# Recurrent scan step: gate and candidate hand-offs between TensorE, ScalarE and VectorE split into separate semaphores, with the state product formed in two halves

A Trainium2 kernel in raw Bass, reviewed for correctness before it was run.

## The reference

~~~python
import numpy as np
import jax
import jax.numpy as jnp
def _softmax(x, axis=-1):
    return jax.nn.softmax(x, axis=axis)
def _gelu(x):
    return jax.nn.gelu(x, approximate=True)
def _silu(x):
    return jax.nn.silu(x)
def _sigmoid(x):
    return jax.nn.sigmoid(x)
def _layernorm(x, axis=-1, eps=1e-05):
    m = jnp.mean(x, axis=axis, keepdims=True)
    v = jnp.var(x, axis=axis, keepdims=True)
    return (x - m) / jnp.sqrt(v + eps)
def _scatter_add(tgt, idx, src, axis=0):
    return tgt.at[idx].add(src)
def _segment_sum(src, seg, n):
    return jax.ops.segment_sum(src, seg, n)
kernel_name = 'mk_cond_resid_d2_seqx_r8_2b165e'
def setup_inputs(seed: int=0):
    np.random.seed(seed)
    _w = jnp.asarray
    def _rec_inputs():
        import jax
        import jax.numpy as jnp
        _rk = jax.random.key(seed)
        x = -0.000125 + 0.9999 * jax.random.normal(jax.random.fold_in(_rk, 1), (8, 256, 128), jnp.float32)
        _lenS = 256 - jax.random.randint(jax.random.fold_in(_rk, 7), (8,), 0, max(1, 256 // 4) + 1, jnp.int32)
        _lenS2 = 256 - jax.random.randint(jax.random.fold_in(_rk, 8), (8,), 0, max(1, 256 // 4) + 1, jnp.int32)
        cond_1024 = -0.00493535 + 1.00056 * jax.random.normal(jax.random.fold_in(_rk, 11), (8, 128), jnp.float32)
        return (x, cond_1024)
    x, cond_1024 = _rec_inputs()
    def _L0_cond_setup():
        import jax, jax.numpy as jnp
        from jax import lax
        import numpy as np
        B, T, U = (64, 64, 128)
        key = jax.random.key(seed)
        k1, k2, k3 = jax.random.split(key, 3)
        x = jax.random.normal(k1, (B, T, U), dtype=jnp.float32)
        h0 = jax.random.normal(k2, (B, U), dtype=jnp.float32)
        limit = float(np.sqrt(6.0 / (2 * U + 2 * U)))
        weight = jax.random.uniform(k3, (2 * U, 2 * U), minval=-limit, maxval=limit, dtype=jnp.float32)
        bias = jnp.zeros((2 * U,), dtype=jnp.float32)
        return {'x': x, 'h0': h0, 'weight': weight, 'bias': bias}
    _L0_cond_all = _L0_cond_setup()
    _L0_cond_in = {k: v for k, v in _L0_cond_all.items() if k in ('weight', 'bias')}
    del _L0_cond_all
    def _L1_cond_setup():
        import math
        import jax, jax.numpy as jnp
        import numpy as np
        EPS = 1e-07
        MAX_TANH_ARG = 1.0 - 1e-05
        def _norm(x):
            return jnp.sqrt(jnp.sum(x * x, axis=-1, keepdims=True)).clip(EPS)
        def logmap0(x):
            n = _norm(x)
            return jnp.arctanh(jnp.clip(n, EPS, MAX_TANH_ARG)) * x / n
        def expmap0(v):
            n = _norm(v)
            return jnp.tanh(n) * v / n
        def mobius_add(x, y):
            x2 = jnp.sum(x * x, -1, keepdims=True)
            y2 = jnp.sum(y * y, -1, keepdims=True)
            xy = jnp.sum(x * y, -1, keepdims=True)
            num = (1 + 2 * xy + y2) * x + (1 - x2) * y
            den = (1 + 2 * xy + x2 * y2).clip(EPS)
            return num / den
        def plin(x, w, b):
            return expmap0(logmap0(x) @ w + b)
        def layer_norm(x, eps=1e-06):
            m = x.mean(-1, keepdims=True)
            v = ((x - m) ** 2).mean(-1, keepdims=True)
            return (x - m) / jnp.sqrt(v + eps)
        def _beta(a, b):
            return math.exp(math.lgamma(a) + math.lgamma(b) - math.lgamma(a + b))
        D, H, FF = (128, 16, 512)
        HD = D // H
        BETA_N = _beta(D / 2, 0.5)
        BETA_H = _beta(HD / 2, 0.5)
        def _to_heads(p):
            B, S, _ = p.shape
            t = logmap0(p).reshape(B, S, H, HD) * (BETA_H / BETA_N)
            return expmap0(jnp.transpose(t, (0, 2, 1, 3)))
        def _from_heads(ph):
            B, _, S, _ = ph.shape
            t = logmap0(ph) * (BETA_N / BETA_H)
            t = jnp.transpose(t, (0, 2, 1, 3)).reshape(B, S, D)
            return expmap0(t)
        key = jax.random.key(seed)
        ks = jax.random.split(key, 20)
        B, S = (4, 128)
        x = expmap0(0.02 * jax.random.normal(ks[0], (B, S, D), jnp.float32))
        t_emb = jax.random.normal(ks[1], (B, 1, D), jnp.float32)
        g = lambda k, sh: 0.02 * jax.random.normal(k, sh, jnp.float32)
        return {'x': x, 't_emb': t_emb, 'w_q': g(ks[2], (D, D)), 'b_q': jnp.zeros((D,), jnp.float32), 'w_k': g(ks[3], (D, D)), 'b_k': jnp.zeros((D,), jnp.float32), 'w_v': g(ks[4], (D, D)), 'b_v': jnp.zeros((D,), jnp.float32), 'w_o': g(ks[5], (D, D)), 'b_o': jnp.zeros((D,), jnp.float32), 'w_f1': g(ks[6], (D, FF)), 'b_f1': jnp.zeros((FF,), jnp.float32), 'w_f2': g(ks[7], (FF, D)), 'b_f2': jnp.zeros((D,), jnp.float32), 'w_ada': g(ks[8], (D, 6 * D)), 'b_ada': jnp.zeros((6 * D,), jnp.float32)}
    _L1_cond_all = _L1_cond_setup()
    _L1_cond_in = {k: v for k, v in _L1_cond_all.items() if k in ('w_q', 'b_q', 'w_k', 'b_k', 'w_v', 'b_v', 'w_o', 'b_o', 'w_f1', 'b_f1', 'w_f2', 'b_f2', 'w_ada', 'b_ada')}
    del _L1_cond_all
    return {'x': x, 'cond_1024': cond_1024, 'L0_cond_weight': _L0_cond_in['weight'], 'L0_cond_bias': _L0_cond_in['bias'], 'L1_cond_w_q': _L1_cond_in['w_q'], 'L1_cond_b_q': _L1_cond_in['b_q'], 'L1_cond_w_k': _L1_cond_in['w_k'], 'L1_cond_b_k': _L1_cond_in['b_k'], 'L1_cond_w_v': _L1_cond_in['w_v'], 'L1_cond_b_v': _L1_cond_in['b_v'], 'L1_cond_w_o': _L1_cond_in['w_o'], 'L1_cond_b_o': _L1_cond_in['b_o'], 'L1_cond_w_f1': _L1_cond_in['w_f1'], 'L1_cond_b_f1': _L1_cond_in['b_f1'], 'L1_cond_w_f2': _L1_cond_in['w_f2'], 'L1_cond_b_f2': _L1_cond_in['b_f2'], 'L1_cond_w_ada': _L1_cond_in['w_ada'], 'L1_cond_b_ada': _L1_cond_in['b_ada']}
def reference(x, cond_1024, L0_cond_weight, L0_cond_bias, L1_cond_w_q, L1_cond_b_q, L1_cond_w_k, L1_cond_b_k, L1_cond_w_v, L1_cond_b_v, L1_cond_w_o, L1_cond_b_o, L1_cond_w_f1, L1_cond_b_f1, L1_cond_w_f2, L1_cond_b_f2, L1_cond_w_ada, L1_cond_b_ada):
    import jax
    import jax.numpy as jnp
    def _L0_cond_ref(x, h0, weight, bias):
        import jax, jax.numpy as jnp
        from jax import lax
        import numpy as np
        B, T, U = (64, 64, 128)
        units = h0.shape[-1]
        def step(h, xt):
            cell_inputs = jnp.concatenate([xt, h], axis=-1)
            m = cell_inputs @ weight + bias
            g_act = m[:, :units]
            c_act = m[:, units:]
            c = jnp.tanh(c_act)
            g = jax.nn.sigmoid(g_act + 1.0)
            h_new = g * h + (1.0 - g) * c
            return (h_new, h_new)
        xs = jnp.swapaxes(x, 0, 1)
        _, ys = lax.scan(step, h0, xs)
        return jnp.swapaxes(ys, 0, 1)
    def _L1_cond_ref(x, t_emb, w_q, b_q, w_k, b_k, w_v, b_v, w_o, b_o, w_f1, b_f1, w_f2, b_f2, w_ada, b_ada):
        import math
        import jax, jax.numpy as jnp
        import numpy as np
        EPS = 1e-07
        MAX_TANH_ARG = 1.0 - 1e-05
        def _norm(x):
            return jnp.sqrt(jnp.sum(x * x, axis=-1, keepdims=True)).clip(EPS)
        def logmap0(x):
            n = _norm(x)
            return jnp.arctanh(jnp.clip(n, EPS, MAX_TANH_ARG)) * x / n
        def expmap0(v):
            n = _norm(v)
            return jnp.tanh(n) * v / n
        def mobius_add(x, y):
            x2 = jnp.sum(x * x, -1, keepdims=True)
            y2 = jnp.sum(y * y, -1, keepdims=True)
            xy = jnp.sum(x * y, -1, keepdims=True)
            num = (1 + 2 * xy + y2) * x + (1 - x2) * y
            den = (1 + 2 * xy + x2 * y2).clip(EPS)
            return num / den
        def plin(x, w, b):
            return expmap0(logmap0(x) @ w + b)
        def layer_norm(x, eps=1e-06):
            m = x.mean(-1, keepdims=True)
            v = ((x - m) ** 2).mean(-1, keepdims=True)
            return (x - m) / jnp.sqrt(v + eps)
        def _beta(a, b):
            return math.exp(math.lgamma(a) + math.lgamma(b) - math.lgamma(a + b))
        D, H, FF = (128, 16, 512)
        HD = D // H
        BETA_N = _beta(D / 2, 0.5)
        BETA_H = _beta(HD / 2, 0.5)
        def _to_heads(p):
            B, S, _ = p.shape
            t = logmap0(p).reshape(B, S, H, HD) * (BETA_H / BETA_N)
            return expmap0(jnp.transpose(t, (0, 2, 1, 3)))
        def _from_heads(ph):
            B, _, S, _ = ph.shape
            t = logmap0(ph) * (BETA_N / BETA_H)
            t = jnp.transpose(t, (0, 2, 1, 3)).reshape(B, S, D)
            return expmap0(t)
        ada = t_emb @ w_ada + b_ada
        sh_msa, sc_msa, g_msa, sh_mlp, sc_mlp, g_mlp = jnp.split(ada, 6, axis=-1)
        residual = x
        xn = layer_norm(logmap0(x))
        xm = expmap0(xn * (1 + sc_msa) + sh_msa)
        q = _to_heads(plin(xm, w_q, b_q))
        k = _to_heads(plin(xm, w_k, b_k))
        v = _to_heads(plin(xm, w_v, b_v))
        qt, kt, vt = (logmap0(q), logmap0(k), logmap0(v))
        scores = jnp.einsum('bhqd,bhkd->bhqk', qt, kt) / math.sqrt(HD)
        attn = jax.nn.softmax(scores, axis=-1)
        out_h = expmap0(jnp.einsum('bhqk,bhkd->bhqd', attn, vt))
        attn_out = plin(_from_heads(out_h), w_o, b_o)
        attn_t = g_msa * logmap0(attn_out)
        x = mobius_add(residual, expmap0(attn_t))
        residual = x
        xn = layer_norm(logmap0(x))
        xm = expmap0(xn * (1 + sc_mlp) + sh_mlp)
        ff = plin(plin(xm, w_f1, b_f1), w_f2, b_f2)
        ff_t = g_mlp * logmap0(ff)
        return mobius_add(residual, expmap0(ff_t))
    x = x + _L0_cond_ref(x, cond_1024, L0_cond_weight, L0_cond_bias)
    x = x + _L1_cond_ref(x, cond_1024[:, None, :], L1_cond_w_q, L1_cond_b_q, L1_cond_w_k, L1_cond_b_k, L1_cond_w_v, L1_cond_b_v, L1_cond_w_o, L1_cond_b_o, L1_cond_w_f1, L1_cond_b_f1, L1_cond_w_f2, L1_cond_b_f2, L1_cond_w_ada, L1_cond_b_ada)
    return x
_drawn_inputs = setup_inputs
def setup_inputs(seed=0):
    import zlib
    import numpy as np
    out = dict(_drawn_inputs(seed))
    spreads = {'L0_cond_bias': (0.0, 0.1),
     'L1_cond_b_q': (0.0, 0.8),
     'L1_cond_b_k': (0.0, 0.8),
     'L1_cond_b_v': (0.0, 0.31),
     'L1_cond_b_o': (0.0, 0.1),
     'L1_cond_b_f1': (0.0, 0.1),
     'L1_cond_b_f2': (0.0, 0.1),
     'L1_cond_b_ada': (0.0, 0.1)}
    factors = {'L1_cond_w_q': 8.0, 'L1_cond_w_k': 8.0, 'L1_cond_w_v': 4.733}
    for name, (base, spread) in spreads.items():
        noise = np.random.default_rng([zlib.crc32(name.encode()), seed]).standard_normal(out[name].shape)
        drawn = base * np.exp(spread * noise) if base else spread * noise
        out[name] = jnp.asarray(drawn.astype(out[name].dtype))
    for name, factor in factors.items():
        out[name] = (out[name] * factor).astype(out[name].dtype)
    return out
~~~

## The kernel before

This version passed the check below.

Parts that the change does not touch are left out, as marked.

~~~python
import math
from contextlib import ExitStack
import concourse.bass as bass
import numpy as np
from concourse import mybir
ALU = mybir.AluOpType
ACT = mybir.ActivationFunctionType
AX = mybir.AxisListType
F32 = mybir.dt.float32
F16 = mybir.dt.float16
I32 = mybir.dt.int32
P = 128
D = 128
NB = 8
STEPS = 256
CH = 64
FIRST = 16
NC = STEPS // CH
NJ = NB // 2
NT = NC * NJ
NH = 16
HD = D // NH
NI = 4
FF = 512
SW = 24
STACK = 32
VW = 32
VC = HD + 1
VP = 2 * VC
NG = NB * NI
QK0 = CH
QK1 = NC * CH
QK = QK0 + QK1
def _beta(a, b):
    return math.exp(math.lgamma(a) + math.lgamma(b) - math.lgamma(a + b))
MAXT = float(np.float32(1.0 - 1e-5))
M_CLIP = float(np.arctanh(np.float64(np.float32(1.0 - 1e-5))))
C_HEAD = _beta(HD / 2, 0.5) / _beta(D / 2, 0.5)
SCALE = 1.0 / math.sqrt(HD)
LN_EPS = 1e-6
EPS = 1e-7
ZS = 64.0
assert math.sqrt(NH) * M_CLIP / C_HEAD < M_CLIP
def batch_of(c, j, slot):
    return 2 * j + (slot ^ (c & 1))
def view(ap, *free):
    return bass.AP(ap.tensor, ap.offset, [list(ap.ap[0])] + [list(f) for f in free])
def tok_base(c):
    return CH * (c + 1)
TOK = dict(hcopy=0, transpose=1, resid=3, moments=5, norm=8, artanh=10, rho=17, xn=19, modulate=21,
# ... lines 51 to 53 left out
LAST = STEPS + 66
TAIL = dict(
# ... lines 56 to 59 left out
TAIL_LAST = dict(
# ... lines 61 to 64 left out
TAIL_BANKS = 3
PSUM_USERS = ("ot0", "ot1", "oT", "wo", "uT", "g", "t2", "gy")
# ... lines 67 to 73 left out
END = tail_base(NJ - 1) + 160
USES = sorted((tail_base(j) + t, j, u) for j in range(NJ) for u, t in psum_ticks(j))
TURN = {(j, u): n for n, (_, j, u) in enumerate(USES)}
# ... lines 77 to 88 left out
def diag_tick(g):
    return LAST + 5 * g
def diag_heads(g, half):
    return [(i, (i + g) % NI) for i in (2 * half, 2 * half + 1)]
def ugrnn_block_kernel(nc, x, cond, w0, b0, wq, bq, wk, bk, wv, bv, wo, bo, wf1, bf1, wf2, bf2, wada,
                       bada, out):
    ctx = ExitStack()
    with ctx:
        def sb(name, shape, dt=F32):
            return ctx.enter_context(nc.sbuf_tensor(name, shape, dt))
        def sem(name):
            return ctx.enter_context(nc.semaphore(name))
        ada_dram = nc.dram_tensor("ada_rows", [NB, 6 * D], F32, kind="Internal").ap()
# ... lines 102 to 146 left out
        NS = 44
# ... lines 148 to 159 left out
        KT = sb("KT", [P, 4, NB, 2, P], F16)
        QT = sb("QT", [P, NJ, 4, NC * P], F16)
        V = sb("V", [P, NB, 2, NH, VP])
        O = sb("O", [P, NJ, 2, NC * P])
# ... lines 164 to 173 left out
        T_O = tail_buffer(0, xT, 0)
        T_OT = tail_buffer(1, xT, 2)
        T_M = tail_buffer(2, flat_y, 0)
        T_X = tail_buffer(3, flat_y, 2)
        T_F = tail_buffer(4, flat_w, 0)
        T_R = tail_buffer(5, flat_e, 0)
        scr_a = sb("scr_a", [P, 4, D])
        zb = ctx.enter_context(nc.psum_tensor("zb", [P, 2, 2, 512], F32))
        tb = ctx.enter_context(nc.psum_tensor("tb", [P, 2, 512], F32))
        firsts = ctx.enter_context(nc.psum_tensor("firsts", [P, 2, 512], F32))
        sbk, ob = firsts[:, 0, :], firsts[:, 1, :]
        def z_bank(t, k):
            if t < FIRST:
                return (sbk, ob)[k]
            return zb[:, t // CH % 2, k, :]
        def xT_bank(c):
            return tb[:, 1, :] if c == 0 else sbk[:, :]
        def score_bank(g):
            part = GROUPS[g][0]
            if part == 0:
                return 0, sbk[:, :]
            return 1 + g % 2, zb[:, 0, g % 2, :]
        def diag_bank(i):
            return zb[:, i // 2, i % 2, 0:QK]
        def diag_o(b):
            return sbk[:, :]
        def tail_bank(j, user):
            return (tb[:, 0, :], tb[:, 1, :], ob[:, :])[TURN[j, user] % TAIL_BANKS]
        GROUPS = att_groups()
        load_scan, load_x0 = sem("load_scan"), sem("load_x0")
        load_x, load_rest = sem("load_x"), sem("load_rest")
        consts = sem("consts")
        consts16 = sem("consts16")
        pool_init = sem("pool_init")
        x_split, w_split = sem("x_split"), sem("w_split")
        condT_ps, condT_sb = sem("condT_ps"), sem("condT_sb")
        xT_ps, xT_sb = sem("xT_ps"), sem("xT_sb")
        hi_ready, lo_ready = sem("hi_ready"), sem("lo_ready")
        gate_z, cand_z = sem("gate_z"), sem("cand_z")
        products = sem("products")
        step_in = sem("step_in")
        ada_ps, ada_sb, ada_dr, mod_in = sem("ada_ps"), sem("ada_sb"), sem("ada_dr"), sem("mod_in")
        w1T_ps, w1T_sb, gw_ps, gw_sb = sem("w1T_ps"), sem("w1T_sb"), sem("gw_ps"), sem("gw_sb")
        beta_ps, beta_sb = sem("beta_ps"), sem("beta_sb")
        bo_split = sem("bo_split")
        h_copied, h_transposed = sem("h_copied"), sem("h_transposed")
        dve_done, act_done, pool_done = sem("dve_done"), sem("act_done"), sem("pool_done")
        tok_moments, tok_norm, tok_a, tok_rho = sem("tok_moments"), sem("tok_norm"), sem("tok_a"), sem("tok_rho")
        tok_xn, tok_u, tok_u2, tok_usq, tok_clip = (sem("tok_xn"), sem("tok_u"), sem("tok_u2"),
                                                    sem("tok_usq"), sem("tok_clip"))
        tok_uT_ps, tok_uT = sem("tok_uT_ps"), sem("tok_uT")
        qkv_ps, qkv_copied, qkv_squared = sem("qkv_ps"), sem("qkv_copied"), sem("qkv_squared")
        qkv_reduced, factor_bits = sem("qkv_reduced"), sem("factor_bits")
        roots, factors = sem("roots"), sem("factors")
        qk_scaled, v_scaled, split_high, split_low = (sem("qk_scaled"), sem("v_scaled"),
                                                      sem("split_high"), sem("split_low"))
        stack_ps, q_stack, k_stack = sem("stack_ps"), sem("q_stack"), sem("k_stack")
        scores_ready, probs_ready, pv_done = sem("scores_ready"), sem("probs_ready"), sem("pv_done")
        o_saved = sem("o_saved")
# ... lines 233 to 258 left out
        def head_factors(eng, q, settled, fused):
# ... lines 260 to 263 left out
            for _ in range(3):
                settled(eng.tensor_tensor(t, r, r, ALU.mult))
                if fused:
                    settled(eng.scalar_tensor_tensor(t, t, -0.5, x, ALU.mult, ALU.mult))
                    settled(eng.scalar_tensor_tensor(r, t, 1.5, r, ALU.add, ALU.mult))
                else:
                    settled(eng.tensor_tensor(t, t, x, ALU.mult))
                    settled(eng.tensor_scalar(t, t, -0.5, 1.5, ALU.mult, ALU.add))
# ... lines 272 to 274 left out
        def q_cols(base, b, chunks):
            s = b % 2
            if len(chunks) == 1:
                c = chunks[0]
                return view(base[:, P * c + CH * (s ^ (c & 1)):P * c + CH * (s ^ (c & 1)) + 1],
                            [1, CH])
            first = base[:, CH * s:CH * s + 1]
# ... lines 282 to 308 left out
        def _(sp):
# ... lines 310 to 313 left out
            for c in range(1, NC):
                for slot in range(2):
                    tile_dma(sp, x, resid, c, slot, False).then_inc(load_x, 16)
            sp.dma_start(wada_s[:, :], wada).then_inc(load_rest, 16)
            sp.dma_start(badar[:, :], row(bada)).then_inc(load_rest, 16)
# ... lines 319 to 352 left out
        LOADS_REST = 16 * 14
        @block.gpsimd
        def _(pool):
            for slot in range(2):
                tile_dma(pool, x, resid, 0, slot, False).then_inc(load_x0, 16)
            done = [0]
            def settled(ins):
# ... lines 360 to 392 left out
            def ln_rho(k, sel, tag, wait):
# ... lines 394 to 398 left out
                return pool.tensor_scalar(off, off, -1.0, None, ALU.mult)
            def pool_xn(dst, src, tag, col):
                return pool.tensor_scalar(dst, src, st("rho" + tag, col), st("off" + tag, col),
                                          ALU.mult, ALU.add)
            def tokens(now):
                pool.wait_ge(mod_in, 64)
                for c in range(NC):
# ... lines 406 to 423 left out
                    for q in range(2):
                        yield from at_ticks(now, base + TOK["factor"][q])
                        if (c, q) != (NC - 1, 1):
                            pool.wait_ge(factor_bits, 2 * c + q + 1)
                            head_factors(pool, q, settled, False).then_inc(roots, 1)
                    for q in range(2):
                        yield from at_ticks(now, base + TOK["values"][q])
# ... lines 431 to 442 left out
            def tail(j):
                def work(now):
# ... lines 445 to 480 left out
                    pool.wait_ge(block_out, NC * j + NC)
                    pool.tensor_tensor(T_R[j], T_R[j], view(resid[:, j, 0:1], [NJ * D, NC], [1, D]),
                                       ALU.add).then_inc(res_ready, 1)
                return work
# ... lines 485 to 487 left out
        def _(pe):
            def transpose(dst, src, ident):
                k = src.ap[0][1]
                return pe.transpose(dst, src, ident[0:k, 0:k])
            def x_transposes(c):
                if c == 0:
                    pe.wait_ge(load_x0, 32)
                else:
                    pe.wait_ge(load_x, 32 * (NC - 1))
                    pe.wait_ge(xT_sb, c)
# ... lines 498 to 500 left out
            def first_x_part():
                n = NB * FIRST
                for k in range(2):
                    pe.matmul(z_bank(0, k)[:, 0:n], w0s[:, k, :], xT[:, 0:n], start=True, stop=False,
                              skip_group_check=True)
                    for half in range(2):
                        pe.matmul(z_bank(0, k)[:, 0:n], b0h[:, half, k, :], onesh[:, 0:n],
                                  start=False, stop=False, skip_group_check=True)
            def x_part(c):
                for k in range(2):
                    for q in range(1 if c == 0 else 0, 4):
                        if k == 0 and c and q == 0:
                            pe.wait_ge(xT_sb, c + 1)
                        pe.matmul(zb[:, c % 2, k, 128 * q:128 * q + 128], w0s[:, k, :],
                                  xT[:, 512 * c + 128 * q:512 * c + 128 * q + 128],
                                  start=(q == (1 if c == 0 else 0)), stop=False,
                                  skip_group_check=True)
                        yield
                    for half in range(2):
                        pe.matmul(zb[:, c % 2, k, :], b0h[:, half, k, :], onesh[:, :],
                                  start=False, stop=False, skip_group_check=True)
                        yield
            pe.wait_ge(load_scan, 64)
            pe.wait_ge(consts, 1)
            transpose(tb[:, 0, 0:NB], condr[:, :], identf).then_inc(condT_ps, 1)
            x_transposes(0)
            pe.wait_ge(x_split, 1)
            pe.wait_ge(xT_sb, 1)
            first_x_part()
            def z_part(src, half, k, t):
                for p in range(2):
                    i = pe.matmul(z_bank(t, k)[:, NB * (t % CH):NB * (t % CH) + NB],
                                  whh[:, half, p, k, :], src[:, NB * p:NB * p + NB],
                                  start=False, stop=False, skip_group_check=True)
                return i
            def step(t):
                pe.wait_ge(hi_ready, t + 1)
                for k in (1, 0):
                    for half in range(2):
                        z_part(prod_hi, half, k, t)
                pe.wait_ge(lo_ready, t + 1)
                z_part(prod_lo, 0, 1, t).then_inc(gate_z, 1)
                z_part(prod_lo, 0, 0, t).then_inc(cand_z, 1)
            def prepare(now):
                yield from at_ticks(now, 1)
                yield from x_part(0)
                yield from at_ticks(now, 12)
                pe.wait_ge(load_rest, LOADS_REST)
                for h in range(2):
                    for q in range(3):
                        cols = slice(384 * h + 128 * q, 384 * h + 128 * q + 128)
                        pe.matmul(tb[0:NB, h, 128 * q:128 * q + 128], condT[:, :], wada_s[:, cols],
                                  start=(q == 0), stop=False, skip_group_check=True)
                        i = pe.matmul(tb[0:NB, h, 128 * q:128 * q + 128], ones[:, 0:NB],
                                      badar[:, cols], start=False, stop=True,
                                      skip_group_check=True)
                        yield
                i.then_inc(ada_ps, 1)
                for c in range(1, NC):
                    yield from at_ticks(now, 16 + 3 * c)
                    x_transposes(c)
# ... lines 562 to 569 left out
                for k in range(4):
                    for cols in (slice(0, D), slice(D, 2 * D + 1)):
                        pe.matmul(sbk[:, cols], ffw[:, k, 0:D], ffw[:, k, cols],
                                  start=(k == 0 and cols.start == 0), stop=(k == 3),
                                  skip_group_check=True)
                        yield
                for k in range(4):
# ... lines 577 to 581 left out
                pe.wait_ge(gw_sb, 1)
                pe.matmul(sbk[:, 0:D + 1], ones[:, :], gwrow[:, :], start=True, stop=True)\
                    .then_inc(beta_ps, 1)
                for c in range(2, NC):
                    yield from at_ticks(now, CH * (c - 1) + 4)
                    yield from x_part(c)
            def tokens(now):
                pe.wait_ge(consts16, 1)
                for c in range(NC):
                    base = tok_base(c)
                    yield from at_ticks(now, base + TOK["transpose"])
                    if c == 0:
                        pe.wait_ge(ada_sb, 1)
                    else:
                        pe.wait_ge(q_stack, NT // NC * c)
                        pe.wait_ge(k_stack, NT // NC * c)
# ... lines 598 to 639 left out
            def attention(now):
                last = {}
                started = set()
                def values(g):
                    pe.wait_ge(probs_ready, g + 1)
                    part, b, i, _, kb, chunks, _ = GROUPS[g]
                    nq = CH * len(chunks)
                    if i == 0 and (b, part) not in started:
                        started.add((b, part))
                        if NB * part + b:
                            pe.wait_ge(o_saved, NB * part + b)
                        else:
                            pe.wait_ge(beta_sb, 1)
                        if part == 0:
                            pe.wait_ge(v_scaled, NJ + b // 2 + 1)
                    c0 = 128 * (i // 2)
                    for n, hg in enumerate(GROUPS[g][3]):
                        ins = pe.matmul(ob[VW * hg:VW * hg + VP, c0:c0 + nq], v_window(b, kb, i, hg),
                                        pr[:, g % 4, nq * n:nq * n + nq], start=(i == 0), stop=False,
                                        skip_group_check=True)
                    ins.then_inc(pv_done, 1)
                def scores(g):
# ... lines 662 to 672 left out
                    for n, hg in enumerate(hgs):
                        rows = slice(STACK * i, STACK * i + STACK)
                        q = q_cols(QT[rows, b // 2, hg, :], b, chunks)
                        ins = pe.matmul(bank[:, nq * n:nq * n + nq], KT[rows, hg, b, kb, :], q,
                                        start=(n == 0), stop=(n == len(hgs) - 1),
                                        skip_group_check=True)
                    ins.then_inc(scores_ready, 1)
                pe.wait_ge(pool_init, 1)
                waiting = []
                for g in range(len(GROUPS)):
# ... lines 683 to 685 left out
                    if GROUPS[g][0] == 0:
                        yield
                    while len(waiting) >= 1 + (1 if GROUPS[g][0] == 0 else 2):
                        values(waiting.pop(0))
                while waiting:
                    values(waiting.pop(0))
                yield from diagonals(now)
            def v_window(b, kb, i, hg):
                hd = NI * hg + i
                if i % 2:
                    return view(V[:, b, kb, hd - 1, VC:VC + 1], [1, VP])
                return view(V[:, b, kb, hd, 0:1], [1, VP])
            def diagonals(now):
                def scores(g, half):
                    b = g // NI
                    if g == 0 and half == 0:
                        pe.wait_ge(probs_ready, len(GROUPS))
                    if g == 0 and half == 1:
                        pe.wait_ge(step_in, 2 * STEPS)
                    if g:
                        pe.wait_ge(diag_probs, 2 * (g - 1) + half + 1)
                    if g % NI == 0 and half == 0:
                        pe.wait_ge(q_stack, NJ * (NC - 1) + b // 2 + 1)
                        pe.wait_ge(k_stack, NJ * (NC - 1) + b // 2 + 1)
                    heads = diag_heads(g, half)
                    for kb in (1, 0):
                        for i, hg in heads:
                            rows = slice(STACK * i, STACK * i + STACK)
                            chunks, cols = (((NC - 1,), slice(0, QK0)),
                                            (tuple(range(NC)), slice(QK0, QK)))[kb]
                            ins = pe.matmul(diag_bank(i)[:, cols], KT[rows, hg, b, kb, :],
                                            q_cols(QT[rows, b // 2, hg, :], b, chunks),
                                            start=(kb == 1), stop=True, skip_group_check=True)
                    ins.then_inc(diag_scores, 1)
                def values(g):
                    b = g // NI
                    pe.wait_ge(diag_probs, 2 * g + 2)
# ... lines 723 to 726 left out
                    for kb in (1, 0):
                        for i, hg in diag_heads(g, 0) + diag_heads(g, 1):
                            c0 = QK1 * (i // 2)
                            if kb:
                                out_cols, src = slice(c0, c0 + QK1), prd[:, g % 3, i, QK0:QK]
                            else:
                                out_cols = slice(c0 + QK1 - QK0, c0 + QK1)
                                src = prd[:, g % 3, i, 0:QK0]
                            ins = pe.matmul(diag_o(b)[VW * hg:VW * hg + VP, out_cols],
                                            v_window(b, kb, i, hg), src,
                                            start=(g % NI == 0 and kb == 1), stop=False,
                                            skip_group_check=True)
                    ins.then_inc(diag_pv, 1)
                for g in range(NG):
# ... lines 741 to 750 left out
            def tail(j):
                def work(now):
# ... lines 753 to 762 left out
                    def products(user, left, right):
                        b = bank(user)
                        for c in range(NC):
                            ins = pe.matmul(b[:, D * c:D * c + D], left[:, c, :], right,
                                            start=(c == 0), stop=True, skip_group_check=True)
                        return ins
                    def transposes(user, src):
                        b = bank(user)
                        for c in range(NC):
# ... lines 772 to 791 left out
                    b = bank("wo")
                    for half in range(2):
                        pe.matmul(b, onesh[:, 0:P], boh[:, half].rearrange("p c d -> p (c d)"),
                                  start=(half == 0), stop=False, skip_group_check=True)
                    for c in range(NC):
                        ins = pe.matmul(b[:, D * c:D * c + D], T_OT[j][:, c, :], wo_s[:, :], start=False,
                                        stop=True, skip_group_check=True)
                    ins.then_inc(wo_ps, 1)
                    yield from at_ticks(now, base + T["utrans"])
# ... lines 801 to 807 left out
                    for c in range(NC):
                        ins = pe.matmul(b[:, c:c + 1], T_OT[j][:, c, :], gw[:, 2 * D:2 * D + 1],
                                        start=(c == 0), stop=True, skip_group_check=True)
                    ins.then_inc(t2_ps, 1)
                    yield from at_ticks(now, base + T["gy"])
# ... lines 813 to 817 left out
        def _(act):
            done = [0]
            def settled(ins):
                done[0] += 1
                ins.then_inc(act_done, 1)
                act.wait_ge(act_done, done[0])
            act.wait_ge(condT_ps, 1)
            act.activation(state[:, 0:NB], tb[:, 0, 0:NB], ACT.Copy, scale=2.0).then_inc(condT_sb, 1)
            act.activation(condT[:, :], tb[:, 0, 0:NB], ACT.Copy).then_inc(condT_sb, 1)
            def copy_xT(c):
                act.wait_ge(xT_ps, c + 1)
                first = xT[:, STEPS // NC * NB * c + batch_of(c, 0, 0):][:, 0:1]
                s = batch_of(c, 0, 1) - batch_of(c, 0, 0)
                act.activation(view(first, [2, NJ], [s, 2], [NB, CH]),
                               xT_bank(c).rearrange("p (j s t) -> p j s t", j=NJ, s=2),
                               ACT.Copy).then_inc(xT_sb, 1)
            copy_xT(0)
            def step(t):
                r = state[:, SW * t:SW * t + 32]
                k = NB * (t % CH)
                act.wait_ge(gate_z, t + 1)
                act.activation(r[:, 24:32], z_bank(t, 1)[:, k:k + NB], ACT.Tanh, scale=-1.0 / ZS)
                act.wait_ge(cand_z, t + 1)
                z = firsts[:, :, k:k + NB] if t < FIRST else zb[:, t // CH % 2, :, k:k + NB]
                act.activation(r[:, 8:24].rearrange("p (a b) -> p a b", a=2), z, ACT.Tanh,
                               scale=1.0 / ZS).then_inc(step_in, 1)
            def prepare(now):
                yield from at_ticks(now, 18)
                act.wait_ge(ada_ps, 1)
                act.activation(ada[:, 0:384], tb[0:NB, 0, 0:384], ACT.Copy)
                settled(act.activation(ada[:, 384:768], tb[0:NB, 1, 0:384], ACT.Copy))
                act.activation(ada[:, D:2 * D], ada[:, D:2 * D], ACT.Copy, bias=1.0)
                act.activation(ada[:, 4 * D:5 * D], ada[:, 4 * D:5 * D], ACT.Copy, bias=1.0)\
                    .then_inc(ada_sb, 1)
                for c in range(1, NC):
                    yield from at_ticks(now, 17 + 3 * c)
                    copy_xT(c)
                yield from at_ticks(now, 43)
                act.wait_ge(w1T_ps, 1)
                act.activation(ffw[:, :, 0:D], ob[:, :].rearrange("p (k n) -> p k n", k=4), ACT.Copy)\
                    .then_inc(w1T_sb, 1)
                yield from at_ticks(now, 58)
                act.wait_ge(gw_ps, 1)
                act.activation(gw[:, 0:2 * D], sbk[:, 0:2 * D], ACT.Copy)
                act.activation(gw[:, 2 * D:2 * D + 1], sbk[:, 2 * D:2 * D + 1], ACT.Copy, scale=2.0)
                act.activation(gwrow[:, :], ob[0:1, D:2 * D + 1], ACT.Copy).then_inc(gw_sb, 1)
                yield from at_ticks(now, 61)
                act.wait_ge(beta_ps, 1)
                act.activation(b12[:, :], sbk[:, 0:D + 1], ACT.Copy).then_inc(beta_sb, 1)
            def tokens(now):
                for c in range(NC):
                    base, sel = tok_base(c), tok_tiles(c)
                    tiles = range(NJ * c, NJ * c + NJ)
                    yield from at_ticks(now, base + TOK["hcopy"])
                    act.wait_ge(step_in, 2 * CH * (c + 1) + (1 if c < NC - 1 else 0))
                    first = state[:, SW * (CH * c + 1) + batch_of(c, 0, 0):][:, 0:1]
                    act.activation(tus[:, :, :].rearrange("p j (s t) -> p j s t", s=2),
                                   view(first, [2, NJ], [batch_of(c, 0, 1) - batch_of(c, 0, 0), 2],
                                        [SW, CH]), ACT.Copy).then_inc(h_copied, 1)
                    yield from at_ticks(now, base + TOK["xn"])
                    act.wait_ge(tok_rho, c + 1)
                    act.wait_ge(tok_moments, c + 1)
                    if c:
                        act.wait_ge(tok_uT_ps, c)
                    for j in (2, 3):
                        i = act.activation(tu[:, j, :], resid[:, NJ * c + j, :], ACT.Identity,
                                           scale=st("rho1", tok_tile(c, j)),
                                           bias=st("off1", tok_tile(c, j)))
                    i.then_inc(tok_xn, 1)
                    def squares_of(tiles):
                        for j in tiles:
                            i = act.activation(scr_a[:, j, :], tu[:, j, :], ACT.Square,
                                               accum_out=st("usq1", tok_tile(c, j)))
# ... lines 891 to 909 left out
                    def high(j):
# ... lines 911 to 914 left out
                        for k in range(2):
                            src = view(y[:, j, D * k:D * k + 1], [HD, NH], [0, 2], [1, HD])
                            dst = view(qs[:, n % 2, k, 0, 0, 0:1], [4 * HD, NH], [(2, 1)[k] * HD, 2],
                                       [1, HD])
                            i = act.activation(dst, src, ACT.Copy)
                        i.then_inc(split_high, 1)
                    def queries(j):
# ... lines 922 to 930 left out
            def attention(now):
# ... lines 932 to 939 left out
                for g in range(NG):
                    for half in range(2):
                        yield from at_ticks(now, diag_tick(g) + 1 + 2 * half)
                        act.wait_ge(diag_scores, 2 * g + half + 1)
                        if g < 3:
                            act.wait_ge(pv_done, len(GROUPS))
# ... lines 946 to 950 left out
            def tail(j):
                def work(now):
                    sel, base, T = pair_tiles(j), tail_base(j), tail_of(j)
                    def squares(junk, src, name, ready):
                        for c in range(NC):
                            i = act.activation(junk[:, c, :], src[:, c, :], ACT.Square,
                                               accum_out=st(name, tok_tile(c, j)))
                        i.then_inc(ready, 1)
                    def scaled(dst, src, name, ready):
                        for c in range(NC):
                            act.activation(dst[:, c, :], src[:, c, :], ACT.Copy,
                                           scale=st(name, tok_tile(c, j))).then_inc(ready, 1)
                    def of_bank(user):
                        return tail_bank(j, user).rearrange("p (c d) -> p c d", c=NC)
# ... lines 965 to 974 left out
                    act.wait_ge(att_n, j + 1)
                    act.activation(st("ath", sel), st("an", sel), ACT.Tanh).then_inc(att_th, 1)
                    yield from at_ticks(now, base + T["ascale"])
                    act.wait_ge(att_co, j + 1)
# ... lines 979 to 981 left out
                    for c in (2, 3):
                        i = act.activation(T_O[j][:, c, :], T_X[j][:, c, :], ACT.Identity,
                                           scale=st("rho2", tok_tile(c, j)),
                                           bias=st("off2", tok_tile(c, j)))
                    i.then_inc(v_xn2, 1)
# ... lines 987 to 1000 left out
                    act.wait_ge(ff_n, j + 1)
                    act.activation(st("fth", sel), st("fn", sel), ACT.Tanh).then_inc(ff_th, 1)
                    if j < NJ - 1:
                        yield from at_ticks(now, base + T["ffscale"])
                        act.wait_ge(ff_co, j + 1)
                        scaled(T_R[j], T_M[j], "fQ", ff_scaled)
                return work
            tails = [tail(j) for j in range(NJ)]
            run(step, [prepare, tokens, attention, *tails])
        @block.vector
        def _(dve):
            done = [0]
            def done_(ins):
                done[0] += 1
                ins.then_inc(dve_done, 1)
            def settle():
                dve.wait_ge(dve_done, done[0])
            def settled(ins):
                done_(ins)
                settle()
            dve.memset(ones[:, :], 1.0)
            dve.memset(onesh[:, :], 1.0)
            dve.wait_ge(load_scan, 64)
            for k, off in ((0, D), (1, 0)):
                s = ZS * (1.0, 0.5)[k]
                dve.tensor_scalar(w0s[:, k, :], w0x[:, off:off + D], s, None, ALU.mult)
                dve.tensor_scalar(whs[:, 0, k, :], w0h[:, off:off + D], s / 4, None, ALU.mult)
                dve.tensor_scalar(whs[:, 1, k, :], w0h[:, off:off + D], s / 2, None, ALU.mult)
                done_(dve.tensor_scalar(b0s[:, k, :], b0row[:, off:off + D], s, (0.0, s)[k],
                                        ALU.mult, ALU.add))
            settle()
            settled(dve.tensor_copy(b0h[:, 0], b0s[:, :, :]))
            dve.tensor_tensor(b0h[:, 1], b0s[:, :, :], b0h[:, 0], ALU.subtract).then_inc(x_split, 1)
            settled(dve.tensor_copy(whh[:, 0], whs[:, :, :, :]))
            dve.tensor_tensor(whh[:, 1], whs[:, :, :, :], whh[:, 0], ALU.subtract).then_inc(w_split, 1)
            done_(dve.memset(prod[:, NB:2 * NB], 0.0))
            dve.wait_ge(condT_sb, 2)
            settled(dve.tensor_scalar(prod[:, 0:NB], state[:, 0:NB], 2.0, None, ALU.mult))
            done_(dve.tensor_copy(prod_hi[:, :], prod[:, :]))
            settle()
            dve.tensor_tensor(prod_lo[:, :], prod[:, :], prod_hi[:, :], ALU.subtract)\
                .then_inc(lo_ready, 1)
            dve.wait_ge(w_split, 1)
            dve.memset(tmp[:, 0, 0, 0:1], 0.0).then_inc(hi_ready, 1)
            def step(t):
                r = state[:, SW * t:SW * t + 32]
                dve.wait_ge(step_in, 2 * t + 1)
                if t < STEPS - 1:
                    dve.scalar_tensor_tensor(prod_hi[:, :], r[:, 16:32], 1.0, r[:, 0:16], ALU.add,
                                             ALU.mult).then_inc(hi_ready, 1)
                dve.scalar_tensor_tensor(prod[:, :], r[:, 16:32], 1.0, r[:, 0:16], ALU.add,
                                         ALU.mult).then_inc(products, 1)
                dve.wait_ge(products, t + 1)
                if t < STEPS - 1:
                    dve.tensor_tensor(prod_lo[:, :], prod[:, :], prod_hi[:, :], ALU.subtract)\
                        .then_inc(lo_ready, 1)
                dve.scalar_tensor_tensor(state[:, SW * (t + 1):SW * (t + 1) + NB], prod[:, 0:NB], 0.5,
                                         prod[:, NB:2 * NB], ALU.mult, ALU.add).then_inc(step_in, 1)
            def prepare(now):
                yield from at_ticks(now, 12)
                dve.wait_ge(load_rest, LOADS_REST)
                rows = view(bor[:, 0:1], [0, NC], [1, D])
                settled(dve.tensor_copy(boh[:, 0], rows))
                dve.tensor_tensor(boh[:, 1], rows, boh[:, 0], ALU.subtract).then_inc(bo_split, 1)
                yield
            def artanh(k, sel, tag, wait, ready, per_piece):
                c = st("cl" + tag, sel)
                size = c.free_size()
                om, op, w, ef, lo, hi_, z, d, zz, l = (tmp[:, k, i, 0:size] for i in range(10))
                eb, mb = itmp[:, k, 0, 0:size], itmp[:, k, 1, 0:size]
                r2, half = math.sqrt(2.0), 0.5 * math.log(2.0)
                n = 0
                dve.wait_ge(*wait)
                chain = (
# ... lines 1075 to 1084 left out
                    (lambda: dve.reciprocal(hi_, hi_), 0),
                    (lambda: dve.tensor_scalar(ef, eb, -127.0, half, ALU.add, ALU.mult), 1),
                    (lambda: dve.tensor_tensor(z, lo, hi_, ALU.mult), 1),
                    (lambda: dve.tensor_tensor(d, c, z, ALU.subtract), 1),
# ... lines 1089 to 1109 left out
            def tokens(now):
                for c in range(NC):
# ... lines 1112 to 1157 left out
                    yield from head_sums(c, NJ - 1)
                    def scale(j, _):
                        if j % 2 == 0:
                            q = j // 2
# ... lines 1162 to 1218 left out
            def attention(now):
                for g, (part, b, i, hgs, *_rest) in enumerate(GROUPS):
# ... lines 1221 to 1230 left out
                    if part == 1:
                        src = view(ob[:, 0:1], [P, 2], [1, CH])
                    dve.tensor_copy(dst, src).then_inc(o_saved, 1)
                for b in range(NB):
                    g = NI * b + NI - 1
# ... lines 1236 to 1265 left out
            def tail(j):
                def work(now):
# ... lines 1268 to 1281 left out
                    for q in range(2):
# ... lines 1283 to 1287 left out
                        for c in (2 * q, 2 * q + 1):
# ... lines 1289 to 1291 left out
                            f = view(r[:, 16 * (c % 2):16 * (c % 2) + 1], [8, 2], [2, 4], [1, 2],
                                     [0, HD])
                            dve.tensor_tensor(dst, src, f, ALU.mult).then_inc(o_ready, 1)
                    yield from at_ticks(now, base + T["m"])
                    dve.wait_ge(wo_ps, j + 1)
# ... lines 1297 to 1394 left out
_INS = ['x', 'cond_1024', 'L0_cond_weight', 'L0_cond_bias', 'L1_cond_w_q', 'L1_cond_b_q', 'L1_cond_w_k',
        'L1_cond_b_k', 'L1_cond_w_v', 'L1_cond_b_v', 'L1_cond_w_o', 'L1_cond_b_o', 'L1_cond_w_f1',
        'L1_cond_b_f1', 'L1_cond_w_f2', 'L1_cond_b_f2', 'L1_cond_w_ada', 'L1_cond_b_ada']
def kernel(**inputs):
# ... lines 1399 to 1402 left out
    for name in _INS:
        a = np.ascontiguousarray(inputs[name])
        arrays[f"in_{name}_dram"] = a
        args.append(nc.dram_tensor(f"in_{name}_dram", a.shape, mybir.dt.from_np(a.dtype),
                                   kind="ExternalInput").ap())
    args.append(nc.dram_tensor("out_0_dram", (NB, STEPS, D), F32, kind="ExternalOutput").ap())
# ... lines 1409 to 1412 left out
~~~

## The change

The change shortens the serial path of the 256-step recurrence. As soon as the gate tanh is ready, VectorE forms the half of `prod_hi` that needs only the gate and the old state, and TensorE starts the next step's matmuls on that half while ScalarE is still computing the candidate tanh. The second half follows under its own semaphore `hc_ready`, and `gate_t` and `cand_t` take over ScalarE's share of `step_in`. The candidate weights are negated so that one activation with scale `-1.0 / ZS` yields both the candidate and the negated gate.

~~~diff
--- before.py
+++ after.py
@@ -207,11 +207,12 @@
         pool_init = sem("pool_init")
         x_split, w_split = sem("x_split"), sem("w_split")
         condT_ps, condT_sb = sem("condT_ps"), sem("condT_sb")
         xT_ps, xT_sb = sem("xT_ps"), sem("xT_sb")
-        hi_ready, lo_ready = sem("hi_ready"), sem("lo_ready")
+        hi_ready, hc_ready, lo_ready = sem("hi_ready"), sem("hc_ready"), sem("lo_ready")
         gate_z, cand_z = sem("gate_z"), sem("cand_z")
         products = sem("products")
+        gate_t, cand_t = sem("gate_t"), sem("cand_t")
         step_in = sem("step_in")
         ada_ps, ada_sb, ada_dr, mod_in = sem("ada_ps"), sem("ada_sb"), sem("ada_dr"), sem("mod_in")
         w1T_ps, w1T_sb, gw_ps, gw_sb = sem("w1T_ps"), sem("w1T_sb"), sem("gw_ps"), sem("gw_sb")
         beta_ps, beta_sb = sem("beta_ps"), sem("beta_sb")
@@ -526,22 +527,24 @@
             x_transposes(0)
             pe.wait_ge(x_split, 1)
             pe.wait_ge(xT_sb, 1)
             first_x_part()
-            def z_part(src, half, k, t):
-                for p in range(2):
-                    i = pe.matmul(z_bank(t, k)[:, NB * (t % CH):NB * (t % CH) + NB],
-                                  whh[:, half, p, k, :], src[:, NB * p:NB * p + NB],
-                                  start=False, stop=False, skip_group_check=True)
-                return i
+            def z_part(src, p, half, k, t):
+                return pe.matmul(z_bank(t, k)[:, NB * (t % CH):NB * (t % CH) + NB],
+                                 whh[:, half, p, k, :], src[:, NB * p:NB * p + NB],
+                                 start=False, stop=False, skip_group_check=True)
             def step(t):
                 pe.wait_ge(hi_ready, t + 1)
-                for k in (1, 0):
-                    for half in range(2):
-                        z_part(prod_hi, half, k, t)
+                for p in range(2):
+                    if p and t:
+                        pe.wait_ge(hc_ready, t)
+                    for k in (1, 0):
+                        for half in range(2):
+                            z_part(prod_hi, p, half, k, t)
                 pe.wait_ge(lo_ready, t + 1)
-                z_part(prod_lo, 0, 1, t).then_inc(gate_z, 1)
-                z_part(prod_lo, 0, 0, t).then_inc(cand_z, 1)
+                for k, z in ((1, gate_z), (0, cand_z)):
+                    z_part(prod_lo, 0, 0, k, t)
+                    z_part(prod_lo, 1, 0, k, t).then_inc(z, 1)
             def prepare(now):
                 yield from at_ticks(now, 1)
                 yield from x_part(0)
                 yield from at_ticks(now, 12)
@@ -700,9 +703,9 @@
                     b = g // NI
                     if g == 0 and half == 0:
                         pe.wait_ge(probs_ready, len(GROUPS))
                     if g == 0 and half == 1:
-                        pe.wait_ge(step_in, 2 * STEPS)
+                        pe.wait_ge(cand_t, STEPS)
                     if g:
                         pe.wait_ge(diag_probs, 2 * (g - 1) + half + 1)
                     if g % NI == 0 and half == 0:
                         pe.wait_ge(q_stack, NJ * (NC - 1) + b // 2 + 1)
@@ -835,13 +838,14 @@
             def step(t):
                 r = state[:, SW * t:SW * t + 32]
                 k = NB * (t % CH)
                 act.wait_ge(gate_z, t + 1)
-                act.activation(r[:, 24:32], z_bank(t, 1)[:, k:k + NB], ACT.Tanh, scale=-1.0 / ZS)
+                act.activation(r[:, 16:24], z_bank(t, 1)[:, k:k + NB], ACT.Tanh, scale=1.0 / ZS)\
+                    .then_inc(gate_t, 1)
                 act.wait_ge(cand_z, t + 1)
                 z = firsts[:, :, k:k + NB] if t < FIRST else zb[:, t // CH % 2, :, k:k + NB]
-                act.activation(r[:, 8:24].rearrange("p (a b) -> p a b", a=2), z, ACT.Tanh,
-                               scale=1.0 / ZS).then_inc(step_in, 1)
+                act.activation(view(r[:, 8:9], [16, 2], [1, NB]), z, ACT.Tanh, scale=-1.0 / ZS)\
+                    .then_inc(cand_t, 1)
             def prepare(now):
                 yield from at_ticks(now, 18)
                 act.wait_ge(ada_ps, 1)
                 act.activation(ada[:, 0:384], tb[0:NB, 0, 0:384], ACT.Copy)
@@ -868,9 +872,9 @@
                 for c in range(NC):
                     base, sel = tok_base(c), tok_tiles(c)
                     tiles = range(NJ * c, NJ * c + NJ)
                     yield from at_ticks(now, base + TOK["hcopy"])
-                    act.wait_ge(step_in, 2 * CH * (c + 1) + (1 if c < NC - 1 else 0))
+                    act.wait_ge(step_in, CH * (c + 1))
                     first = state[:, SW * (CH * c + 1) + batch_of(c, 0, 0):][:, 0:1]
                     act.activation(tus[:, :, :].rearrange("p j (s t) -> p j s t", s=2),
                                    view(first, [2, NJ], [batch_of(c, 0, 1) - batch_of(c, 0, 0), 2],
                                         [SW, CH]), ACT.Copy).then_inc(h_copied, 1)
@@ -1021,9 +1025,9 @@
             dve.memset(ones[:, :], 1.0)
             dve.memset(onesh[:, :], 1.0)
             dve.wait_ge(load_scan, 64)
             for k, off in ((0, D), (1, 0)):
-                s = ZS * (1.0, 0.5)[k]
+                s = ZS * (-1.0, 0.5)[k]
                 dve.tensor_scalar(w0s[:, k, :], w0x[:, off:off + D], s, None, ALU.mult)
                 dve.tensor_scalar(whs[:, 0, k, :], w0h[:, off:off + D], s / 4, None, ALU.mult)
                 dve.tensor_scalar(whs[:, 1, k, :], w0h[:, off:off + D], s / 2, None, ALU.mult)
                 done_(dve.tensor_scalar(b0s[:, k, :], b0row[:, off:off + D], s, (0.0, s)[k],
@@ -1043,12 +1047,18 @@
             dve.wait_ge(w_split, 1)
             dve.memset(tmp[:, 0, 0, 0:1], 0.0).then_inc(hi_ready, 1)
             def step(t):
                 r = state[:, SW * t:SW * t + 32]
-                dve.wait_ge(step_in, 2 * t + 1)
+                if t:
+                    dve.wait_ge(step_in, t)
+                dve.wait_ge(gate_t, t + 1)
                 if t < STEPS - 1:
-                    dve.scalar_tensor_tensor(prod_hi[:, :], r[:, 16:32], 1.0, r[:, 0:16], ALU.add,
+                    dve.scalar_tensor_tensor(prod_hi[:, 0:NB], r[:, 16:24], 1.0, r[:, 0:8], ALU.add,
                                              ALU.mult).then_inc(hi_ready, 1)
+                dve.wait_ge(cand_t, t + 1)
+                if t < STEPS - 1:
+                    dve.scalar_tensor_tensor(prod_hi[:, NB:2 * NB], r[:, 24:32], 1.0, r[:, 8:16], ALU.add,
+                                             ALU.mult).then_inc(hc_ready, 1)
                 dve.scalar_tensor_tensor(prod[:, :], r[:, 16:32], 1.0, r[:, 0:16], ALU.add,
                                          ALU.mult).then_inc(products, 1)
                 dve.wait_ge(products, t + 1)
                 if t < STEPS - 1:
~~~

## The check

The check is the build for the chip, then a run in the instruction-level simulator with its race detector on. The run must end, and the outputs must be finite and agree with the reference within bounds. The ways it can end:

A. it passes
B. a data race: two accesses to the same memory (SBUF, PSUM or DRAM) that nothing orders, a PSUM bank conflict among them
C. a semaphore race: a wait that different increments can meet, or an increment or clear that is not ordered with a wait and can change what the wait sees
D. deadlock or hang: instructions wait on each other for ever, whether the build finds the cycle, the simulator stops, or the run times out
E. NaN or inf turns up in an output or on the way
F. wrong values: finite, but they differ from the reference by more than the check allows
G. a read of memory that was never written or still holds another tile's data, or an access out of bounds
H. the build refuses the kernel: no space, an operand or instruction that the hardware rules do not allow, or a check of the builder such as low-precision accumulation
I. the chip stops the program with an error

## The review, before the run

**Algebra.** For k=0, `s = ZS * (-1.0, 0.5)[k]` negates `w0s`, `whs` and `b0s`, so the candidate bank holds -ZS·c. With `scale=-1.0 / ZS` the activation gives tanh(c) in columns 8:16.
- The same instruction gives -tanh(g/2) from the gate bank.
- `view(r[:, 8:9], [16, 2], [1, NB])` places that in columns 24:32, and the gate op fills 16:24 with the positive sign.
- The products and the 0.5 update are unchanged. The gate bias offset `(0.0, s)[k]` keeps its sign. Safe.

**Counts.**
- `hi_ready` is 1 after the memset and t+2 after VectorE's step t. TensorE waits t+1. Safe.
- `hc_ready` is t+1 after step t. TensorE waits t, and skips the wait at t=0, where the whole of `prod_hi` was settled before the memset. Safe.
- `lo_ready` is unchanged.
- `gate_t` and `cand_t` each rise once per step. `cand_t >= STEPS` before diagonal half 1 covers ScalarE's last read of `zb[:, 1]`.
- `step_in` now has only VectorE's increment, 256 in all. The h copy's `CH * (c + 1)` is exactly the last state write it needs.
- No wait cycle appears. Each of these semaphores has one incrementing engine.

**SBUF.**
- `prod_hi[:, 0:NB]` is overwritten after `gate_t >= t+1`. That follows `gate_z`, which sits on a matmul issued after every `prod_hi` matmul of step t. Safe.
- `prod_hi[:, NB:]` and `prod_lo` are overwritten after `cand_t`. Safe.
- `r[:, 24:32]` is the next state's slot. ScalarE writes it first, `cand_t` orders VectorE's reads, and the `products` wait precedes the state write. Safe.
- `prod_lo` reads both halves of `prod_hi` behind the `products` wait, as before.

**PSUM.** This deserves the least trust. ScalarE's second activation of step t reads both banks: `z = firsts[:, :, k:k + NB]` or `zb[:, t // CH % 2, :, k:k + NB]`. In the old code `hi_ready` rose only after `step_in >= 2t+1`, which included that activation's completion. TensorE therefore could not write either bank for step t+1 while it ran.

Now VectorE raises `hi_ready` after only `step_in >= t` and `gate_t >= t+1`. TensorE's step t+1 passes `pe.wait_ge(hi_ready, t + 1)` (value t+2 for that trip) and issues four p=0 matmuls, two into bank k=1 and two into bank k=0. The wait `hc_ready`, which does imply `cand_t`, comes only at p=1. Nothing orders those four writes after the candidate activation's read.

Take t=20. ScalarE reads columns 160:168 of `zb[:, 0, 0]` and `zb[:, 0, 1]`. Once `gate_t` reaches 21, VectorE does one 8-column op and `hi_ready` reaches 22. TensorE then writes columns 168:176 of the same two banks on all 128 partitions.

The bytes differ, so values in a plain simulation could be right. The bank and every quadrant are the same, however. The Trainium skill's page "PSUM — Partial Sum Buffer" says a TensorE write beside a ScalarE read of one bank and quadrant collides even at disjoint columns, and that ordering must be by bank and quadrant.

The overlap is also likely in time. The candidate activation can start as `gate_t` fires, because `cand_z` trails `gate_z` by only two small matmuls. The skill's page "ScalarE: Activation LUTs" gives about 186 ns fixed cost for an activation with immediate scale and bias. One short VectorE op stands between `gate_t` and TensorE's first write.

The pattern recurs on nearly every step. The exception is t=15 to 16, where the step moves from `firsts` to `zb`. Two repairs are open: hold the p=0 matmuls until `cand_t`, or alternate steps between bank pairs.

Chances: A 15%, B 76%, C 2%, D 2%, E 1%, F 2%, G 1%, H 1%, I 0%.

Forecast: B

## The result

The version failed with a data race.

~~~text
PsumBankConflict: PSUM bank conflict (core 0): PE WRITE(firsts) and the earlier Activation READ(firsts) both use PSUM bank 7, partitions 0-31, and nothing orders them: the earlier instruction is Activation instruction #5 and engine PE is only synchronized with Activation instructions through #4. Two engines may not access one 2048-byte PSUM bank within the same 32-partition quadrant at the same time, reads included and whether or not their bytes overlap (here partitions 0-127 on Activation and 0-127 on PE): the bank is one single-ported RAM per partition and the hardware does not arbitrate. On trn2 the NEFF runs to completion and NRT reports TRAINIUM_NC_ERROR_TYPE_PSUM_COLLISION (NRT_EXEC_COMPLETED_WITH_ERR, code 1004), a colliding read can return corrupted data and a colliding Activation or DVE write is mostly dropped; measured for every pairing of a PE write, an Activation read or write and a DVE read or write in one block, clean across quadrants and across banks. Order the two with a semaphore wait, or put them on different banks. (neuron-cc's scheduler fences such pairs, in a pass concourse does not run; Tile serializes the accesses to each PSUM bank.)
Prior Instruction I-6643 : ACT Activation wait:S[cand_z]>=1 out=[dt.float32@state_set+8:[[6176, 128], [16, 2], [1, 8]]] in=[dt.float32@firsts_set:[[1024, 128], [512, 2], [1, 8]], 0, -0.015625, 0] func=ActivationFunctionType.Tanh  update:S[cand_t]++1
Current Instruction I-824 :  PE Matmult wait:S[hi_ready]>=2 out=[dt.float32@firsts_set+520:[[1024, 128], [1, 8]]] in=[dt.float16@prod_hi_set:[[16, 128], [1, 8]], dt.float16@whh_set+128:[[1024, 128], [1, 128]]] start_tensor_calc=False stop_tensor_calc=False tile_size=(128, 128) tile_position=(0, 0) 
~~~

## The repair

A later version passed the same check. Against the failing version:

~~~diff
--- before.py
+++ after.py
@@ -528,23 +528,23 @@
             pe.wait_ge(x_split, 1)
             pe.wait_ge(xT_sb, 1)
             first_x_part()
             def z_part(src, p, half, k, t):
                 return pe.matmul(z_bank(t, k)[:, NB * (t % CH):NB * (t % CH) + NB],
                                  whh[:, half, p, k, :], src[:, NB * p:NB * p + NB],
                                  start=False, stop=False, skip_group_check=True)
             def step(t):
                 pe.wait_ge(hi_ready, t + 1)
-                for p in range(2):
-                    if p and t:
-                        pe.wait_ge(hc_ready, t)
-                    for k in (1, 0):
-                        for half in range(2):
+                if t:
+                    pe.wait_ge(hc_ready, t)
+                for k in (1, 0):
+                    for half in range(2):
+                        for p in range(2):
                             z_part(prod_hi, p, half, k, t)
                 pe.wait_ge(lo_ready, t + 1)
                 for k, z in ((1, gate_z), (0, cand_z)):
                     z_part(prod_lo, 0, 0, k, t)
                     z_part(prod_lo, 1, 0, k, t).then_inc(z, 1)
             def prepare(now):
                 yield from at_ticks(now, 1)
                 yield from x_part(0)
                 yield from at_ticks(now, 12)
~~~

## Why

**The fault.** In the version after the change, TensorE's step waits `pe.wait_ge(hi_ready, t + 1)` and then issues the p=0 matmuls. The wait `pe.wait_ge(hc_ready, t)` stands behind `if p and t:`, so of the `prod_hi` matmuls it guards only those with p=1.

VectorE's step raises `hi_ready` after `dve.wait_ge(gate_t, t + 1)` and one 8-column op on the gate half. Only afterwards does it wait `dve.wait_ge(cand_t, t + 1)`. A `hi_ready` count therefore proves that the gate activation is finished and says nothing about the candidate activation of the same step.

The candidate activation still reads both banks of the step: `z = firsts[:, :, k:k + NB] if t < FIRST else ...`. In the version before, one `step_in` increment on that activation stood in front of `hi_ready`, which ordered the read before the next step's writes without any line saying so.

**How the message arises.** The prior instruction waits `S[cand_z]>=1`, which is `t + 1` with t=0. It reads `firsts` with the pattern `[512, 2], [1, 8]`: columns 0 to 7 of both banks. In code order ScalarE runs two copies of the transposed condition, `copy_xT(0)`, the gate tanh of step 0, then this one. That makes it #5 and the gate tanh #4.

The current instruction waits `S[hi_ready]>=2`, so it is in step t=1. Its output is `firsts_set+520`, which is 512 + 8: bank `ob`, the gate bank k=1, column `NB * 1`. Its weights are at `whh_set+128`, which is half 0, p=0, k=1. It is the first matmul of step 1.

The count `hi_ready` = 2 comes from VectorE's gate-half op of step 0, which followed `gate_t` = 1, the increment on #4. That is why "engine PE is only synchronized with Activation instructions through #4". `zb` and `tb` take six banks, so the second bank of `firsts` is bank 7, as reported. Columns 0 to 7 and 8 to 15 do not overlap, but the bank and the partitions are the same.

**The repair.** The line that matters is `if t: pe.wait_ge(hc_ready, t)`, moved in front of every matmul of the step. On trip t it needs the `hc_ready` increment of VectorE's step t-1. That op was issued after `dve.wait_ge(cand_t, t + 1)` for that trip, so the candidate activation of step t-1 has completed. This is a real ordering and a cure.

The wait is skipped at t=0, where no earlier candidate activation exists.

The reordering of the loops to k, half, p has no part in removing the race. It returns the matmuls to the order they had before the change. The split of `prod_hi` and the new semaphores `gate_t`, `cand_t` and `hc_ready` stay.

The price is that TensorE no longer starts the next step while the candidate tanh runs. VectorE still forms the gate half early.

**Not settled.** The run stopped at the first conflict, so conflicts on later trips of the failing version are inferred from the code. Timings of the three versions are not shown.

## On a chip

It would very likely do harm. The PSUM page of the Trainium skill reports that a TensorE write overlapping a ScalarE read in one bank and quadrant raises `PSUM_COLLISION` (status 1004) even at disjoint columns and can return wrong data to the reader, which here would feed a wrong tanh into the recurrence. That the two overlap in time on a chip is inferred from the code and was not run.

## The review in hindsight

The forecast was right. The deciding step was to ask what `hi_ready` still proves after its producer was moved ahead of the candidate: "Now VectorE raises `hi_ready` after only `step_in >= t` and `gate_t >= t+1`." The review then compared banks instead of columns, and it noted that `hc_ready` implies `cand_t` but comes only at p=1.

The worked trip was t=20 to 21. The tool stopped at t=0 to 1, the first trip on which the pattern exists. "The pattern recurs on nearly every step" covers that trip.

One detail is incomplete. The review names t=15 to 16 as the exception. `zb[:, t // CH % 2, k, :]` also changes bank pair at t=63 to 64, 127 to 128 and 191 to 192, so those trips are exceptions too.

Of the two repairs it offered, holding the p=0 matmuls until `cand_t` is in effect the one that passed, through `hc_ready`. Alternating bank pairs was not run.

## What to carry to other kernels

When one semaphore is split so that a consumer can start earlier, list every access that the old count ordered, reads of the consumer's output banks included, and find the new wait that covers each one. In PSUM do this by bank and 32-partition quadrant, because a TensorE write beside a ScalarE read conflicts even when their columns differ. An instruction that reads two banks must be taken to be reading both until it finishes, and the hardware does not hold a writer back, so a signal from an earlier instruction on the same engine does not show that either bank is free.
